# A change to a kernel

A Trainium2 kernel in Tile. Each change is traced through the code before it is run; then its result is given, and at the end why.

## The inputs

The reference program's inputs, by name, type and shape:

~~~text
L0_attn_x: float32 [2, 1024, 512]
L0_attn_Wq: float32 [512, 512]
L0_attn_bq: float32 [512]
L0_attn_Wk: float32 [128, 512]
L0_attn_bk: float32 [128]
L0_attn_Wv: float32 [128, 512]
L0_attn_bv: float32 [128]
L0_attn_Wo: float32 [512, 512]
L0_attn_bo: float32 [512]
L0_ffn_gate_w: float32 [1408, 512]
L0_ffn_up_w: float32 [1408, 512]
L0_ffn_down_w: float32 [512, 1408]
L0_ffn_gate_s: float32 [1408]
L0_ffn_up_s: float32 [1408]
L0_ffn_down_s: float32 [512]
~~~

## The kernel

This version passes the check below.

~~~python
import math
import concourse.bass as bass
import concourse.tile as tile
from concourse import mybir
from concourse.masks import make_identity
F32 = mybir.dt.float32
AF = mybir.ActivationFunctionType
ALU = mybir.AluOpType
AX = mybir.AxisListType
PSUM = bass.MemoryType.PSUM
P = 128
B, T, D = 2, 1024, 512
HQ, HKV, HD = 32, 8, 16
G = HQ // HKV
E = 32
INTER = 1408
NT = T // P
NC = D // P
NF = INTER // P
W = D + 2 * HKV * HD
QK = D + HKV * HD
KV = D + HKV * HD
HALF = 512
NH = T // HALF
TH = HALF // P
SCALE = 1.0 / math.sqrt(HD)
EPS = 1e-5
TB = 512
NB = B * T // TB
TBT = TB // P
def attn_ffn_kernel(tc, x, wqkv, bqkv, wo, bo, rope, wg, wu, wd, gs, us, ds, out):
    nc = tc.nc
    def pool(name, bufs=1, **kw):
        return tc.alloc_tile_pool(name=name, bufs=bufs, **kw)
    base = pool("base")
    ident = base.tile([P, P], F32, name="ident")
    make_identity(nc, ident)
    epst = base.tile([P, 1], F32, name="epst")
    nc.vector.memset(epst, EPS)
    xr = []
    for b in range(B):
        xr_b = base.tile([P, NT, D], F32, name=f"xr{b}")
        xr.append(xr_b)
    dsb = base.tile([P, D], F32, name="dsb")
    gst = base.tile([P, NF], F32, name="gst")
    ust = base.tile([P, NF], F32, name="ust")
    ap1 = pool("ap1")
    ap2 = pool("ap2", 2)
    ap3 = pool("ap3", 3)
    qp1 = pool("qp1", side="right")
    qp2 = pool("qp2", 2, side="right")
    ps_a = pool("ps_a", 3, space=PSUM)
    ps_b = pool("ps_b", 3, space=PSUM)
    ps_v = pool("ps_v", 1, space=PSUM)
    ps_t = pool("ps_t", 1, space=PSUM)
    def load_x(b, t0, t1):
        nc.sync.dma_start(
            out=xr[b][:, t0:t1, :],
            in_=x[b, t0 * P : t1 * P, :].rearrange("(t p) d -> p t d", p=P),
        )
    wqkv_sb = qp1.tile([P, NC, W], F32, name="wqkv_sb")
    bqkv_sb = qp1.tile([P, W], F32, name="bqkv_sb")
    rope_sb = qp1.tile([P, NT, 2, HD], F32, name="rope_sb")
    rows = [qp1.tile([P, NT, W], F32, name=f"rows{b}") for b in range(B)]
    wo_sb = ap1.tile([P, NC, D], F32, name="wo_sb")
    bo_sb = ap1.tile([P, D], F32, name="bo_sb")
    load_x(0, 0, 1)
    for c in range(NC):
        nc.sync.dma_start(out=wqkv_sb[:, c, :], in_=wqkv[:, c, :])
    nc.sync.dma_start(out=bqkv_sb, in_=bqkv.to_broadcast([P, W]))
    nc.sync.dma_start(out=rope_sb, in_=rope)
    load_x(0, 1, 4)
    load_x(0, 4, 8)
    load_x(1, 0, 4)
    load_x(1, 4, 8)
    nc.sync.dma_start(out=wo_sb, in_=wo)
    nc.sync.dma_start(out=bo_sb, in_=bo.to_broadcast([P, D]))
    nc.sync.dma_start(out=dsb, in_=ds.to_broadcast([P, D]))
    nc.sync.dma_start(out=gst, in_=gs)
    nc.sync.dma_start(out=ust, in_=us)
    ka = ap1.tile([P, NT, G, E], F32, name="ka")
    nc.gpsimd.memset(ka, 1.0)
    qas, vas = [], []
    for i in range(2):
        qa = ap1.tile([P, NT, G, E], F32, name=f"qa{i}")
        nc.gpsimd.memset(qa, 0.0)
        qas.append(qa)
    for i in range(3):
        va = ap1.tile([P, NT, E], F32, name=f"va{i}")
        nc.gpsimd.memset(va, 1.0)
        vas.append(va)
    def transposed(src, dst):
        pt = ps_t.tile([P, 4, P], F32, tag="pt", name="pt")
        for c in range(4):
            nc.tensor.transpose(pt[:, c, :], src(c), ident)
        nc.scalar.copy(dst, pt)
    XT, AT = {}, {}
    def qkv_turn(b, t):
        XT[b, t] = qp2.tile([P, NC, P], F32, tag="xT", name="xT")
        transposed(lambda c: xr[b][:, t, c * P : (c + 1) * P], XT[b, t])
    def qkv(b, t):
        xT = XT.pop((b, t))
        raw = qp2.tile([P, W], F32, tag="raw", name="raw")
        for n0, n1 in ((0, D), (D, W)):
            pq = ps_a.tile([P, HALF], F32, tag="pa", name="pq")
            for c in range(NC):
                nc.tensor.matmul(
                    pq[:, 0 : n1 - n0],
                    xT[:, c, :],
                    wqkv_sb[:, c, n0:n1],
                    start=c == 0,
                    stop=c == NC - 1,
                )
            nc.vector.tensor_tensor(raw[:, n0:n1], pq[:, 0 : n1 - n0], bqkv_sb[:, n0:n1], ALU.add)
        nh = HQ + HKV
        heads = raw[:, 0:QK].rearrange("p (h d) -> p h d", d=HD)
        r1 = qp1.tile([P, nh, HD], F32, tag="r1", name="r1")
        r2 = qp1.tile([P, nh, HD], F32, tag="r2", name="r2")
        h2 = HD // 2
        nc.gpsimd.tensor_tensor(
            r1, heads, rope_sb[:, t, 0:1, :].to_broadcast([P, nh, HD]), ALU.mult
        )
        for to, fr in ((0, h2), (h2, 0)):
            nc.gpsimd.tensor_tensor(
                r2[:, :, to : to + h2],
                heads[:, :, fr : fr + h2],
                rope_sb[:, t, 1:2, to : to + h2].to_broadcast([P, nh, h2]),
                ALU.mult,
            )
        nc.gpsimd.tensor_tensor(
            rows[b][:, t, 0:QK],
            r1.rearrange("p h d -> p (h d)"),
            r2.rearrange("p h d -> p (h d)"),
            ALU.add,
        )
        nc.gpsimd.tensor_copy(rows[b][:, t, KV:W], raw[:, KV:W])
    units = [(b, g) for b in range(B) for g in range(HKV)]
    KT, QT, QBT, MX = {}, {}, {}, {}
    def prep_copies(u):
        b, g = units[u]
        nc.gpsimd.tensor_copy(
            ka[:, :, :, 0:HD],
            rows[b][:, :, D + g * HD : D + (g + 1) * HD].unsqueeze(2).to_broadcast([P, NT, G, HD]),
        )
        nc.gpsimd.tensor_copy(
            qas[u % 2][:, :, :, 0:HD],
            rows[b][:, :, g * G * HD : (g + 1) * G * HD].rearrange("p t (j d) -> p t j d", d=HD),
        )
        nc.gpsimd.tensor_copy(
            vas[u % 3][:, :, 0:HD], rows[b][:, :, KV + g * HD : KV + (g + 1) * HD]
        )
        KT[u] = ap3.tile([P, T], F32, tag="KT", name=f"KT{u}")
        QT[u] = ap2.tile([P, T], F32, tag="QT", name=f"QT{u}")
    def turned(rows_of, to, half):
        transposed(
            lambda c: rows_of[:, half * TH + c, :, :].rearrange("p j e -> p (j e)"),
            to[:, half * HALF : (half + 1) * HALF].rearrange("p (c n) -> p c n", n=P),
        )
    def max_pair(u, s, heads):
        t, half = divmod(s, NH)
        if u not in MX:
            MX[u] = ap2.tile([P, NT, G, NH], F32, tag="mx", name=f"mx{u}")
        made = []
        for j in heads:
            pa = ps_a.tile([P, HALF], F32, tag="pa", name="pa")
            nc.tensor.matmul(
                pa,
                QT[u][j * E : j * E + HD, t * P : (t + 1) * P],
                KT[u][j * E : j * E + HD, half * HALF : (half + 1) * HALF],
                start=True,
                stop=True,
            )
            made.append((j, pa))
        for j, pa in made:
            nc.vector.tensor_reduce(MX[u][:, t, j, half : half + 1], pa, AX.X, ALU.max)
    def max_rows(u, half):
        if half == 0:
            QBT[u] = ap2.tile([P, T], F32, tag="QBT", name=f"QBT{u}")
        ts = slice(half * TH, (half + 1) * TH)
        nc.vector.tensor_reduce(
            qas[u % 2][:, ts, :, HD], MX[u][:, ts, :, :], AX.X, ALU.max, negate=True
        )
    def exp_pair(u, s, heads, prob):
        qh, kc = divmod(s, NT)
        made = []
        for j in heads:
            pb = ps_b.tile([P, HALF], F32, tag="pb", name="pb")
            r = slice(j * E, j * E + HD + 1)
            nc.tensor.matmul(
                pb,
                KT[u][r, kc * P : (kc + 1) * P],
                QBT[u][r, qh * HALF : (qh + 1) * HALF],
                start=True,
                stop=True,
            )
            made.append((j, pb))
        for j, pb in made:
            nc.scalar.activation(prob[:, j, :], pb, AF.Exp, scale=SCALE)
    PV = {}
    def av(u, s, prob):
        qh, kc = divmod(s, NT)
        if kc == 0:
            PV[u, qh] = ps_v.tile([P, HALF], F32, tag="pv", name="pv")
        for j in range(G):
            nc.tensor.matmul(
                PV[u, qh][j * E : (j + 1) * E, :],
                vas[u % 3][:, kc, :],
                prob[:, j, :],
                start=kc == 0,
                stop=kc == NT - 1,
            )
        if kc == NT - 1:
            o = ap2.tile([P, HALF], F32, tag="o", name="o")
            nc.vector.tensor_copy(o, PV.pop((u, qh)))
            PV["o"] = (u, qh, o)
    ATT = {}
    def normalise():
        u, qh, o = PV.pop("o")
        b, g = units[u]
        if b not in ATT:
            ATT[b] = ap1.tile([P, NT, D], F32, tag="att", name=f"att{b}")
        pt = ps_t.tile([P, TH, P], F32, tag="pt", name="pt")
        for c in range(TH):
            nc.tensor.transpose(pt[:, c, :], o[:, c * P : (c + 1) * P], ident)
        pt = pt.rearrange("p c (j e) -> p c j e", e=E)
        rec = ap2.tile([P, TH, G], F32, tag="rec", name="rec")
        nc.vector.reciprocal(rec, pt[:, :, :, HD])
        nc.vector.tensor_tensor(
            ATT[b][:, qh * TH : (qh + 1) * TH, g * G * HD : (g + 1) * G * HD].rearrange(
                "p c (j d) -> p c j d", d=HD
            ),
            pt[:, :, :, 0:HD],
            rec.unsqueeze(3).to_broadcast([P, TH, G, HD]),
            ALU.mult,
        )
    def stats(mv_t, row, p):
        st = p.tile([P, 6], F32, tag="st", name="st")
        nc.vector.bn_stats(st, row)
        nc.vector.bn_aggr(mv_t, st)
    def rstd(mv, p, n):
        sd = p.tile([P, n], F32, tag="sd", name="sd")
        nc.scalar.activation(sd, mv[:, :, 1], AF.Sqrt, bias=epst)
        rs = p.tile([P, n], F32, tag="rs", name="rs")
        nc.vector.reciprocal(rs, sd)
        return rs
    MV = {}
    def residual_bias(b):
        nc.gpsimd.tensor_tensor(
            xr[b], xr[b], bo_sb.unsqueeze(1).to_broadcast([P, NT, D]), ALU.add
        )
    def project_turn(b, t):
        AT[b, t] = ap2.tile([P, NC, P], F32, tag="attT", name="attT")
        transposed(lambda c: ATT[b][:, t, c * P : (c + 1) * P], AT[b, t])
    def project(b, t):
        if b not in MV:
            MV[b] = ap2.tile([P, NT, 2], F32, tag="mv", name=f"mv{b}")
        attT = AT.pop((b, t))
        py = ps_a.tile([P, D], F32, tag="pa", name="py")
        for c in range(NC):
            nc.tensor.matmul(py, attT[:, c, :], wo_sb[:, c, :], start=c == 0, stop=c == NC - 1)
        nc.vector.tensor_tensor(xr[b][:, t, :], py, xr[b][:, t, :], ALU.add)
        stats(MV[b][:, t, :], xr[b][:, t, :], ap2)
    def norm1(b):
        rs = rstd(MV[b], ap2, NT)
        for t in range(NT):
            nc.vector.tensor_scalar(
                xr[b][:, t, :],
                xr[b][:, t, :],
                MV[b][:, t, 0:1],
                rs[:, t : t + 1],
                ALU.subtract,
                ALU.mult,
            )
    n_units = len(units)
    n_steps = NH * NT
    beside = {}
    def at(u, s, *calls):
        n = u * n_steps + s
        beside.setdefault(n, []).extend(calls)
    for u in range(n_units):
        if u:
            at(u, 0, lambda u=u: max_rows(u, 1))
            at(u, 1, normalise)
            at(u, 2, lambda u=u: turned(qas[u % 2], QBT[u], 1))
        at(u, 10, normalise)
        if u + 1 < n_units:
            at(u, NT, lambda u=u: max_rows(u + 1, 0))
            at(u, NT + 3, lambda u=u: turned(qas[(u + 1) % 2], QBT[u + 1], 0))
        if u + 2 < n_units:
            at(u, NT + 2, lambda u=u: prep_copies(u + 2))
            for half in range(NH):
                at(u, NT + 4 + 2 * half, lambda u=u, half=half: turned(ka, KT[u + 2], half))
                at(
                    u,
                    NT + 5 + 2 * half,
                    lambda u=u, half=half: turned(qas[u % 2], QT[u + 2], half),
                )
    for b in range(1, B):
        for t in range(NT):
            u, s = (b - 1) * HKV + 2 + t // 2, (3, 6)[t % 2]
            at(u, s, lambda b=b, t=t: qkv_turn(b, t))
            at(u, s + 1, lambda b=b, t=t: qkv(b, t))
        at((b - 1) * HKV + 6, 3, lambda b=b: residual_bias(b))
        for t in range(NT):
            at(b * HKV, t + 1, lambda b=b, t=t: project_turn(b - 1, t))
            at(b * HKV, t + 2, lambda b=b, t=t: project(b - 1, t))
        at(b * HKV, NT + 3, lambda b=b: norm1(b - 1))
    order = tc.manual_schedule()
    order.__enter__()
    qkv_turn(0, 0)
    for t in range(NT):
        if t + 1 < NT:
            qkv_turn(0, t + 1)
        qkv(0, t)
    residual_bias(0)
    for u in (0, 1):
        prep_copies(u)
        for half in range(NH):
            turned(ka, KT[u], half)
            turned(qas[u], QT[u], half)
        if u == 0:
            for s in range(n_steps):
                for heads in ((0, 1), (2, 3)):
                    max_pair(0, s, heads)
            for half in range(NH):
                max_rows(0, half)
                turned(qas[0], QBT[0], half)
    fp = wg_sb = wu_sb = None
    late = None
    for u in range(n_units):
        for s in range(n_steps):
            prob = ap2.tile([P, G, HALF], F32, tag="prob", name="prob")
            for i in range(2):
                exp_pair(u, s, (2 * i, 2 * i + 1), prob)
                if u + 1 < n_units:
                    max_pair(u + 1, s, (2 - 2 * i, 3 - 2 * i))
            if late is not None:
                av(*late)
            late = (u, s, prob)
            for f in beside.get(u * n_steps + s, ()):
                f()
        if u == n_units - 3:
            qp2.release()
            qp1.release()
            fp = pool("fp", side="right")
            wg_sb = fp.tile([P, NC, INTER], F32, name="wg_sb")
            wu_sb = fp.tile([P, NC, INTER], F32, name="wu_sb")
            for c in range(NC):
                nc.sync.dma_start(out=wg_sb[:, c, :], in_=wg[:, c, :])
                nc.sync.dma_start(out=wu_sb[:, c, :], in_=wu[:, c, :])
    av(*late)
    normalise()
    project_turn(B - 1, 0)
    for t in range(NT):
        if t + 1 < NT:
            project_turn(B - 1, t + 1)
        project(B - 1, t)
    norm1(B - 1)
    order.__exit__(None, None, None)
    for p in (ps_t, ps_v, ps_b, ps_a, ap3, ap2, ap1):
        p.release()
    fp1 = pool("fp1")
    fp2 = pool("fp2", 2)
    ps_g = pool("ps_g", 2, space=PSUM)
    ps_u = pool("ps_u", 2, space=PSUM)
    ps_d = pool("ps_d", 2, space=PSUM)
    ps_x = pool("ps_x", 2, space=PSUM)
    wd_sb = fp1.tile([P, NF, D], F32, name="wd_sb")
    nc.sync.dma_start(out=wd_sb, in_=wd)
    def tokens(n, t):
        i = n * TBT + t
        return xr[i // NT][:, i % NT, :]
    def ffn_in(n):
        x1T = fp2.tile([P, NC, TB], F32, tag="x1T", name="x1T")
        for t in range(TBT):
            px = ps_x.tile([P, NC, P], F32, tag="px", name="px")
            for c in range(NC):
                nc.tensor.transpose(px[:, c, :], tokens(n, t)[:, c * P : (c + 1) * P], ident)
            nc.vector.tensor_copy(x1T[:, :, t * P : (t + 1) * P], px)
        return x1T
    def ffn_hidden(x1T, h, f):
        pg = ps_g.tile([P, TB], F32, tag="pg", name="pg")
        pu = ps_u.tile([P, TB], F32, tag="pu", name="pu")
        for w, p in ((wg_sb, pg), (wu_sb, pu)):
            for c in range(NC):
                nc.tensor.matmul(
                    p, w[:, c, f * P : (f + 1) * P], x1T[:, c, :], start=c == 0, stop=c == NC - 1
                )
        sg = fp2.tile([P, TB], F32, tag="sg", name="sg")
        nc.scalar.activation(sg, pg, AF.Sigmoid, scale=gst[:, f : f + 1])
        gg = fp2.tile([P, TB], F32, tag="gg", name="gg")
        nc.vector.scalar_tensor_tensor(gg, pg, gst[:, f : f + 1], sg, ALU.mult, ALU.mult)
        nc.vector.scalar_tensor_tensor(h[:, f, :], pu, ust[:, f : f + 1], gg, ALU.mult, ALU.mult)
    def ffn_out(n, h):
        mv = fp2.tile([P, TBT, 2], F32, tag="mv2", name="mv2")
        for t in range(TBT):
            pd = ps_d.tile([P, D], F32, tag="pd", name="pd")
            for f in range(NF):
                nc.tensor.matmul(
                    pd, h[:, f, t * P : (t + 1) * P], wd_sb[:, f, :], start=f == 0, stop=f == NF - 1
                )
            y = fp2.tile([P, D], F32, tag="y", name="y")
            nc.vector.tensor_tensor(y, pd, dsb, ALU.mult)
            nc.vector.tensor_tensor(tokens(n, t), y, tokens(n, t), ALU.add)
            stats(mv[:, t, :], tokens(n, t), fp2)
        rs = rstd(mv, fp2, TBT)
        for t in range(TBT):
            yo = fp2.tile([P, D], F32, tag="yo", name="yo")
            nc.vector.tensor_scalar(
                yo, tokens(n, t), mv[:, t, 0:1], rs[:, t : t + 1], ALU.subtract, ALU.mult
            )
            i = n * TBT + t
            nc.sync.dma_start(out=out[i // NT, (i % NT) * P : (i % NT + 1) * P, :], in_=yo)
    before = None
    x1T = ffn_in(0)
    for n in range(NB):
        h = fp2.tile([P, NF, TB], F32, tag="h", name="h")
        for f in range(NF):
            ffn_hidden(x1T, h, f)
            if f == 1 and before is not None:
                ffn_out(*before)
        before = (n, h)
        if n + 1 < NB:
            x1T = ffn_in(n + 1)
    ffn_out(*before)
    for p in (ps_x, ps_d, ps_u, ps_g, fp2, fp1, fp, base):
        p.release()
def _laid_out(i):
    import numpy as np
    def chunks(w):
        wt = np.asarray(w).T
        return np.ascontiguousarray(wt.reshape(-1, P, wt.shape[1]).transpose(1, 0, 2))
    qkv = [np.asarray(i[f"L0_attn_{k}"]) for k in ("Wq", "Wk", "Wv")]
    bias = [np.asarray(i[f"L0_attn_{k}"]) for k in ("bq", "bk", "bv")]
    inv = (1.0 / np.float32(10000.0) ** (np.arange(0, HD, 2, dtype=np.float32) / np.float32(HD))).astype(
        np.float32
    )
    ang = np.arange(T, dtype=np.float32)[:, None] * inv[None, :]
    cos, sin = np.cos(ang), np.sin(ang)
    rope = np.stack([np.concatenate([cos, cos], 1), np.concatenate([-sin, sin], 1)], 1)
    rope = rope.astype(np.float32).reshape(NT, P, 2, HD).transpose(1, 0, 2, 3)
    return {
        "x": np.asarray(i["L0_attn_x"]),
        "wqkv": chunks(np.concatenate(qkv, 0)),
        "bqkv": np.concatenate(bias)[None, :],
        "wo": chunks(i["L0_attn_Wo"]),
        "bo": np.asarray(i["L0_attn_bo"])[None, :],
        "rope": rope,
        "wg": chunks(i["L0_ffn_gate_w"]),
        "wu": chunks(i["L0_ffn_up_w"]),
        "wd": chunks(i["L0_ffn_down_w"]),
        "gs": np.asarray(i["L0_ffn_gate_s"]).reshape(NF, P).T,
        "us": np.asarray(i["L0_ffn_up_s"]).reshape(NF, P).T,
        "ds": np.asarray(i["L0_ffn_down_s"])[None, :],
    }
def kernel(**inputs):
    import numpy as np
    import concourse.bacc as bacc
    from concourse.bass_utils import run_bass_kernel_spmd
    nc = bacc.Bacc("TRN2", target_bir_lowering=False, num_devices=1)
    arrays, args = {}, []
    for name, a in _laid_out(inputs).items():
        a = np.ascontiguousarray(a)
        arrays[f"in_{name}_dram"] = a
        args.append(
            nc.dram_tensor(f"in_{name}_dram", a.shape, mybir.dt.from_np(a.dtype), kind="ExternalInput").ap()
        )
    args.append(nc.dram_tensor("out_0_dram", (B, T, D), F32, kind="ExternalOutput").ap())
    with tile.TileContext(nc) as tc:
        attn_ffn_kernel(tc, *args)
    r = run_bass_kernel_spmd(nc, [arrays], core_ids=[0])
    return r.results[0]["out_0_dram"]
~~~

## The check

Each version is built for the chip and then run in the instruction-level simulator with its race detector on. The run must end, and the outputs must be finite and agree with the reference within bounds. A version can fail by a data race, a semaphore race, a deadlock, NaN or inf, wrong values, a read of memory that it has not written, or a refusal by the build. The simulator fills memory that was never written with NaN and refuses most reads of bytes that still belong to an earlier tile. Tile gives a tile its slot at its first write; tiles of one tag take their slots in the order in which the code first writes them, while other ready work may be reordered; a deadlock over slots is found when the kernel is built.

## Change 1, to the kernel above

~~~diff
--- before.py
+++ after.py
@@ -4,10 +4,12 @@
 from concourse import mybir
 from concourse.masks import make_identity
 F32 = mybir.dt.float32
+F32R = mybir.dt.float32r
 AF = mybir.ActivationFunctionType
 ALU = mybir.AluOpType
 AX = mybir.AxisListType
 PSUM = bass.MemoryType.PSUM
+DRAM = bass.MemoryType.DRAM
 P = 128
 B, T, D = 2, 1024, 512
 HQ, HKV, HD = 32, 8, 16
@@ -44,6 +46,7 @@
     dsb = base.tile([P, D], F32, name="dsb")
     gst = base.tile([P, NF], F32, name="gst")
     ust = base.tile([P, NF], F32, name="ust")
+    dram = pool("dram", space=DRAM)
     ap1 = pool("ap1")
     ap2 = pool("ap2", 2)
     ap3 = pool("ap3", 3)
@@ -61,7 +64,6 @@
     wqkv_sb = qp1.tile([P, NC, W], F32, name="wqkv_sb")
     bqkv_sb = qp1.tile([P, W], F32, name="bqkv_sb")
     rope_sb = qp1.tile([P, NT, 2, HD], F32, name="rope_sb")
-    rows = [qp1.tile([P, NT, W], F32, name=f"rows{b}") for b in range(B)]
     wo_sb = ap1.tile([P, NC, D], F32, name="wo_sb")
     bo_sb = ap1.tile([P, D], F32, name="bo_sb")
     load_x(0, 0, 1)
@@ -78,17 +80,21 @@
     nc.sync.dma_start(out=dsb, in_=ds.to_broadcast([P, D]))
     nc.sync.dma_start(out=gst, in_=gs)
     nc.sync.dma_start(out=ust, in_=us)
-    ka = ap1.tile([P, NT, G, E], F32, name="ka")
-    nc.gpsimd.memset(ka, 1.0)
-    qas, vas = [], []
-    for i in range(2):
-        qa = ap1.tile([P, NT, G, E], F32, name=f"qa{i}")
-        nc.gpsimd.memset(qa, 0.0)
-        qas.append(qa)
-    for i in range(3):
-        va = ap1.tile([P, NT, E], F32, name=f"va{i}")
+    qkT = []
+    for b in range(B):
+        qkT_b = dram.tile([2, QK, T], F32, name=f"qkT{b}")
+        qkT.append(qkT_b)
+    vas, mts = [], []
+    for b in range(B):
+        va = ap1.tile([P, NT, HKV, E], F32, name=f"va{b}")
         nc.gpsimd.memset(va, 1.0)
         vas.append(va)
+    ones = ap1.tile([P, P], F32R, name="ones")
+    nc.gpsimd.memset(ones.bitcast(F32), 1.0)
+    for i in range(2):
+        mt = ap1.tile([P, T], F32R, name=f"mt{i}")
+        nc.gpsimd.memset(mt.bitcast(F32), 0.0)
+        mts.append(mt)
     def transposed(src, dst):
         pt = ps_t.tile([P, 4, P], F32, tag="pt", name="pt")
         for c in range(4):
@@ -127,84 +133,115 @@
                 rope_sb[:, t, 1:2, to : to + h2].to_broadcast([P, nh, h2]),
                 ALU.mult,
             )
+        if t % TH == 0:
+            RW[b, t // TH] = qp1.tile([P, TH, QK], F32, tag="rows", name="rows")
         nc.gpsimd.tensor_tensor(
-            rows[b][:, t, 0:QK],
+            RW[b, t // TH][:, t % TH, :],
             r1.rearrange("p h d -> p (h d)"),
             r2.rearrange("p h d -> p (h d)"),
             ALU.add,
         )
-        nc.gpsimd.tensor_copy(rows[b][:, t, KV:W], raw[:, KV:W])
+        nc.gpsimd.tensor_copy(
+            vas[b][:, t, :, 0:HD], raw[:, KV:W].rearrange("p (g d) -> p g d", d=HD)
+        )
+    RW = {}
+    def qk_turn(b, half, c):
+        rows = RW[b, half]
+        pt = ps_t.tile([P, TH, P], F32, tag="pt", name="pt")
+        for t in range(TH):
+            nc.tensor.transpose(pt[:, t, :], rows[:, t, c * P : (c + 1) * P], ident)
+        pt = pt.rearrange("p t n -> p (t n)")
+        hi = qp2.tile([P, HALF], F32R, tag="hi", name="hi")
+        lo = qp2.tile([P, HALF], F32R, tag="lo", name="lo")
+        nc.scalar.copy(hi, pt)
+        nc.vector.tensor_tensor(lo, pt, hi.bitcast(F32), ALU.subtract)
+        for i, x in enumerate((hi, lo)):
+            nc.sync.dma_start(
+                out=qkT[b][i, c * P : (c + 1) * P, half * HALF : (half + 1) * HALF],
+                in_=x.bitcast(F32),
+            )
     units = [(b, g) for b in range(B) for g in range(HKV)]
-    KT, QT, QBT, MX = {}, {}, {}, {}
-    def prep_copies(u):
+    KS, QH, QL, MX, MM = {}, {}, {}, {}, {}
+    def prep(u):
         b, g = units[u]
-        nc.gpsimd.tensor_copy(
-            ka[:, :, :, 0:HD],
-            rows[b][:, :, D + g * HD : D + (g + 1) * HD].unsqueeze(2).to_broadcast([P, NT, G, HD]),
-        )
-        nc.gpsimd.tensor_copy(
-            qas[u % 2][:, :, :, 0:HD],
-            rows[b][:, :, g * G * HD : (g + 1) * G * HD].rearrange("p t (j d) -> p t j d", d=HD),
-        )
-        nc.gpsimd.tensor_copy(
-            vas[u % 3][:, :, 0:HD], rows[b][:, :, KV + g * HD : KV + (g + 1) * HD]
-        )
-        KT[u] = ap3.tile([P, T], F32, tag="KT", name=f"KT{u}")
-        QT[u] = ap2.tile([P, T], F32, tag="QT", name=f"QT{u}")
-    def turned(rows_of, to, half):
-        transposed(
-            lambda c: rows_of[:, half * TH + c, :, :].rearrange("p j e -> p (j e)"),
-            to[:, half * HALF : (half + 1) * HALF].rearrange("p (c n) -> p c n", n=P),
-        )
-    def max_pair(u, s, heads):
+        KS[u] = ap3.tile([P, T], F32R, tag="KS", name=f"KS{u}")
+        QH[u] = ap3.tile([P, T], F32R, tag="QH", name=f"QH{u}")
+        QL[u] = ap3.tile([P, T], F32R, tag="QL", name=f"QL{u}")
+        for j in range(G):
+            for r in range(2):
+                to = slice(j * E + r * HD, j * E + (r + 1) * HD)
+                h = (g * G + j) * HD
+                for x, src in (
+                    (KS[u], qkT[b][r, D + g * HD : D + (g + 1) * HD, :]),
+                    (QH[u], qkT[b][0, h : h + HD, :]),
+                    (QL[u], qkT[b][1, h : h + HD, :]),
+                ):
+                    nc.sync.dma_start(out=x[to, :].bitcast(F32), in_=src)
+    PA, PB = {}, {}
+    def max_pass(u, s, j, i):
         t, half = divmod(s, NH)
         if u not in MX:
             MX[u] = ap2.tile([P, NT, G, NH], F32, tag="mx", name=f"mx{u}")
-        made = []
-        for j in heads:
-            pa = ps_a.tile([P, HALF], F32, tag="pa", name="pa")
-            nc.tensor.matmul(
-                pa,
-                QT[u][j * E : j * E + HD, t * P : (t + 1) * P],
-                KT[u][j * E : j * E + HD, half * HALF : (half + 1) * HALF],
-                start=True,
-                stop=True,
-            )
-            made.append((j, pa))
-        for j, pa in made:
-            nc.vector.tensor_reduce(MX[u][:, t, j, half : half + 1], pa, AX.X, ALU.max)
-    def max_rows(u, half):
-        if half == 0:
-            QBT[u] = ap2.tile([P, T], F32, tag="QBT", name=f"QBT{u}")
+        r = slice(j * E, (j + 1) * E)
+        if i == 0:
+            PA[j] = ps_a.tile([P, HALF], F32, tag="pa", name="pa")
+        nc.tensor.matmul(
+            PA[j],
+            (QH, QL)[i][u][r, t * P : (t + 1) * P],
+            KS[u][r, half * HALF : (half + 1) * HALF],
+            start=i == 0,
+            stop=i == 1,
+        )
+        if i == 1:
+            nc.vector.tensor_reduce(MX[u][:, t, j, half : half + 1], PA.pop(j), AX.X, ALU.max)
+    def max_halves(u, half):
+        neg = ap2.tile([P, TH, G], F32, tag="neg", name="neg")
         ts = slice(half * TH, (half + 1) * TH)
-        nc.vector.tensor_reduce(
-            qas[u % 2][:, ts, :, HD], MX[u][:, ts, :, :], AX.X, ALU.max, negate=True
-        )
-    def exp_pair(u, s, heads, prob):
+        nc.vector.tensor_reduce(neg, MX[u][:, ts, :, :], AX.X, ALU.max, negate=True)
+        MM[u, half] = ap2.tile([P, G, 2, TH], F32R, tag="mm", name="mm")
+        hi, lo = (MM[u, half][:, :, i, :].rearrange("p j t -> p t j") for i in range(2))
+        nc.gpsimd.tensor_copy(hi, neg)
+        nc.gpsimd.tensor_tensor(lo, neg, hi.bitcast(F32), ALU.subtract)
+    def max_turn(u, half):
+        mm = MM.pop((u, half)).bitcast(F32).rearrange("p j i t -> p (j i t)")
+        pt = ps_t.tile([P, HALF], F32, tag="pt", name="pt")
+        nc.tensor.transpose(pt[0:E, 0:P], mm, ident)
+        mr = ap2.tile([E, P], F32R, tag="mr", name="mr")
+        nc.scalar.copy(mr, pt[0:E, 0:P])
+        for j in range(G):
+            for i in range(2):
+                r = (j * 2 + i) * TH
+                nc.sync.dma_start(
+                    out=mts[u % 2][
+                        j * E + i : j * E + i + 1, half * HALF : (half + 1) * HALF
+                    ].bitcast(F32).rearrange("o (t n) -> o t n", n=P),
+                    in_=mr[r : r + TH, :].bitcast(F32),
+                )
+    def exp_pass(u, s, j, i, prob):
         qh, kc = divmod(s, NT)
-        made = []
-        for j in heads:
-            pb = ps_b.tile([P, HALF], F32, tag="pb", name="pb")
-            r = slice(j * E, j * E + HD + 1)
-            nc.tensor.matmul(
-                pb,
-                KT[u][r, kc * P : (kc + 1) * P],
-                QBT[u][r, qh * HALF : (qh + 1) * HALF],
-                start=True,
-                stop=True,
-            )
-            made.append((j, pb))
-        for j, pb in made:
-            nc.scalar.activation(prob[:, j, :], pb, AF.Exp, scale=SCALE)
+        r = slice(j * E, (j + 1) * E)
+        q = slice(qh * HALF, (qh + 1) * HALF)
+        if i == 0:
+            PB[j] = ps_b.tile([P, HALF], F32, tag="pb", name="pb")
+        nc.tensor.matmul(
+            PB[j],
+            ones[r, :] if i == 2 else KS[u][r, kc * P : (kc + 1) * P],
+            (QH[u], QL[u], mts[u % 2])[i][r, q],
+            start=i == 0,
+            stop=i == 2,
+        )
+        if i == 2:
+            nc.scalar.activation(prob[:, j, :], PB.pop(j), AF.Exp, scale=SCALE)
     PV = {}
     def av(u, s, prob):
+        b, g = units[u]
         qh, kc = divmod(s, NT)
         if kc == 0:
             PV[u, qh] = ps_v.tile([P, HALF], F32, tag="pv", name="pv")
         for j in range(G):
             nc.tensor.matmul(
                 PV[u, qh][j * E : (j + 1) * E, :],
-                vas[u % 3][:, kc, :],
+                vas[b][:, kc, g, :],
                 prob[:, j, :],
                 start=kc == 0,
                 stop=kc == NT - 1,
@@ -279,28 +316,25 @@
         beside.setdefault(n, []).extend(calls)
     for u in range(n_units):
         if u:
-            at(u, 0, lambda u=u: max_rows(u, 1))
+            at(u, 0, lambda u=u: max_halves(u, 1))
             at(u, 1, normalise)
-            at(u, 2, lambda u=u: turned(qas[u % 2], QBT[u], 1))
+            at(u, 2, lambda u=u: max_turn(u, 1))
         at(u, 10, normalise)
         if u + 1 < n_units:
-            at(u, NT, lambda u=u: max_rows(u + 1, 0))
-            at(u, NT + 3, lambda u=u: turned(qas[(u + 1) % 2], QBT[u + 1], 0))
+            at(u, NT, lambda u=u: max_halves(u + 1, 0))
+            at(u, NT + 3, lambda u=u: max_turn(u + 1, 0))
         if u + 2 < n_units:
-            at(u, NT + 2, lambda u=u: prep_copies(u + 2))
-            for half in range(NH):
-                at(u, NT + 4 + 2 * half, lambda u=u, half=half: turned(ka, KT[u + 2], half))
-                at(
-                    u,
-                    NT + 5 + 2 * half,
-                    lambda u=u, half=half: turned(qas[u % 2], QT[u + 2], half),
-                )
+            at(u, 2, lambda u=u: prep(u + 2))
     for b in range(1, B):
+        u0 = (b - 1) * HKV
         for t in range(NT):
-            u, s = (b - 1) * HKV + 2 + t // 2, (3, 6)[t % 2]
-            at(u, s, lambda b=b, t=t: qkv_turn(b, t))
-            at(u, s + 1, lambda b=b, t=t: qkv(b, t))
-        at((b - 1) * HKV + 6, 3, lambda b=b: residual_bias(b))
+            u, n = ((u0 + 1 + t // 2, 3 + 3 * (t % 2)), (u0 + 4, 3 * (t - TH) + 2))[t // TH]
+            at(u, n, lambda b=b, t=t: qkv_turn(b, t))
+            at(u, n + 1, lambda b=b, t=t: qkv(b, t))
+        for half in range(NH):
+            for c in range(QK // P):
+                at(u0 + 3 + 2 * half, 3 + c, lambda b=b, half=half, c=c: qk_turn(b, half, c))
+        at(u0 + 6, 3, lambda b=b: residual_bias(b))
         for t in range(NT):
             at(b * HKV, t + 1, lambda b=b, t=t: project_turn(b - 1, t))
             at(b * HKV, t + 2, lambda b=b, t=t: project(b - 1, t))
@@ -312,28 +346,33 @@
         if t + 1 < NT:
             qkv_turn(0, t + 1)
         qkv(0, t)
+        if t % TH == TH - 1:
+            for c in range(QK // P):
+                qk_turn(0, t // TH, c)
     residual_bias(0)
-    for u in (0, 1):
-        prep_copies(u)
-        for half in range(NH):
-            turned(ka, KT[u], half)
-            turned(qas[u], QT[u], half)
-        if u == 0:
-            for s in range(n_steps):
-                for heads in ((0, 1), (2, 3)):
-                    max_pair(0, s, heads)
-            for half in range(NH):
-                max_rows(0, half)
-                turned(qas[0], QBT[0], half)
+    prep(0)
+    prep(1)
+    for s in range(n_steps):
+        for j, i in ((0, 0), (1, 0), (0, 1), (1, 1), (2, 0), (3, 0), (2, 1), (3, 1)):
+            max_pass(0, s, j, i)
+    for half in range(NH):
+        max_halves(0, half)
+        max_turn(0, half)
+    passes = (
+        "B0 B2 A3 B2 A1 B2 A1 B3 B1 B0 B1 B0 B3 A2 A0 B3 A2 A3 A0 B1"
+    ).split()
     fp = wg_sb = wu_sb = None
     late = None
     for u in range(n_units):
         for s in range(n_steps):
             prob = ap2.tile([P, G, HALF], F32, tag="prob", name="prob")
-            for i in range(2):
-                exp_pair(u, s, (2 * i, 2 * i + 1), prob)
-                if u + 1 < n_units:
-                    max_pair(u + 1, s, (2 - 2 * i, 3 - 2 * i))
+            done = {}
+            for x in passes:
+                i = done[x] = done.get(x, -1) + 1
+                if x[0] == "B":
+                    exp_pass(u, s, int(x[1]), i, prob)
+                elif u + 1 < n_units:
+                    max_pass(u + 1, s, int(x[1]), i)
             if late is not None:
                 av(*late)
             late = (u, s, prob)
@@ -357,7 +396,7 @@
         project(B - 1, t)
     norm1(B - 1)
     order.__exit__(None, None, None)
-    for p in (ps_t, ps_v, ps_b, ps_a, ap3, ap2, ap1):
+    for p in (ps_t, ps_v, ps_b, ps_a, ap3, ap2, ap1, dram):
         p.release()
     fp1 = pool("fp1")
     fp2 = pool("fp2", 2)
~~~

### Trace

1. The hunks, in order.
   - `F32R` and `DRAM` are named, and pool `dram` is added.
   - `rows0/rows1`, `ka` and `qas` go. `vas` becomes one `[P, NT, HKV, E]` tile per batch. `ones` and two `mts` (F32R) come in, with DRAM tiles `qkT0/1` of `[2, 640, 1024]`.
   - `qkv` writes `RW[b, half]` (qp1 tag "rows", one slot) and `vas[b]`. `qk_turn` transposes, splits hi/lo and stores to `qkT`.
   - `prep` fills KS, QH and QL (ap3, three slots each) by 24 DMAs. `max_pass` uses two matmuls, `exp_pass` three.
   - `max_halves` and `max_turn` put the negated maxima into `mts`.
   - The `beside` schedule, the prologue, `passes` and the release list change.

2. Do the counts in `passes` close every group? B0 is at places 1, 10, 12; B1 at 9, 11, 20; B2 at 2, 4, 6; B3 at 8, 13, 16. A0 is at 15, 19; A1 at 5, 7; A2 at 14, 17; A3 at 3, 18. Each B gets i=0,1,2 and each A i=0,1, so `start=i == 0` and the stop flags match.

3. PSUM slots: ps_a 3, ps_b 3, ps_v 1, ps_t 1, eight banks. In B order, B0 and B2 open, B2 ends at place 6, B3 opens at 8, B1 at 9. Live then are B0, B3, B1, so three slots suffice if B1 takes B2's. For A: A3 and A1 open, A1 ends at 7, A2 opens at 14, A0 at 15; live are A3, A2, A0. Would a strict rotation give A0 the slot of A3, which closes only at 18? Tile allocates from a free pool, so A1's freed slot serves. The exp of B2 and the reduction of A1 are emitted before the reuse, so no wait points forward. All groups close by the step's end, so `pq` and `py` find ps_a free.

4. Row tiles: head j reads partitions 32j to 32j+31. Each open group has its own bank, so two row tiles never write one bank together, which the Trainium skill's PSUM page marks as a collision. A bank changes row tile only after its ACT or DVE reader.

5. Arithmetic: KS rows 0–15 of a head hold K hi and 16–31 K lo; QH and QL repeat in both halves. The two passes give (Khi+Klo)(Qhi+Qlo). The third, with `ones`, adds the two nonzero `mts` rows, hi and lo of the negated maximum. A rounding error there is constant per query and also enters the sum column, so it cancels.

6. Are all rows written before they are read? `to` covers 32j+16r to 32j+16r+15 for j 0..3, r 0..1: all 128 partitions. `ones` and `mts` are memset whole. `vas[b]` is memset to 1 and columns 0:16 replaced, so column `HD` keeps the ones.

7. Index map of `max_turn`: `mm` flattens to (j, i, t), so row `(j * 2 + i) * TH + t`, column p. Last trip j=3, i=1: r=28, rows 28:32 go to partition 97 of `mts`, 512 columns as t by n. That is token order. The destination is `[1, 4, 128]` and the source `[4, 128]`: would the builder reject the extra unit dimension? Element counts agree, the partition is dim 0 on both sides, and no later dim steps partitions, the case the DMA page warns about. Whether equal ranks are demanded is not shown by the printed lines; this stays a build risk.

8. `rows` has one slot of 4·640·4 = 10240 bytes. Batch 0: after t=3, five `qk_turn` calls read it, then t=4 takes the slot. Batch 1: `qkv` t=0..3 at (1,4), (1,7), (2,4), (2,7); turns of half 0 at (3,3..7); t=4..7 at (4,3), (4,6), (4,9), (4,12); turns of half 1 at (5,3..7); `prep(8)` at (6,2). The order holds. `residual_bias(1)` at (6,3) follows the last turn of x at (4,11).

9. DRAM round trip: stores and loads both go out on SP, and the DMA page says the same queue does not order a read behind a write. `qkT` is a pool tile, so its accesses are traced as read-after-write and Tile puts the completion wait in. That closes it.

10. `mts[u % 2]`: `max_turn(u+1, 0)` at (u,11) writes the other parity, last read by unit u-1. `max_turn(u, 1)` at (u,2) writes columns 512:1024, first read at s=8. `max_halves(u+1, 0)` at (u,8) needs t 0..3, finished at s=7; `max_halves(u, 1)` at (u,0) needs t 4..7, finished at (u-1,15). Both are in time.

11. KS ring: `prep(u+2)` at (u,2) reuses unit u-1's slot, whose last exp matmul is at (u-1,15). Units u and u+1 hold the other two. SP waits only on earlier-emitted work, the late `wg` loads included, so no cycle arises.

12. Operands: `hi` and `lo` are written as F32R by ACT and DVE; the subtraction has one PSUM input. Gpsimd touches only SBUF (`neg`, `mm`). DMAs go through `bitcast(F32)` on each F32R side, avoiding the cast that the DMA page reserves to gpsimd. Both matmul operands are F32R. A builder check on F32R bytes landed by an F32 DMA cannot be seen here.

13. Space: base about 35.4 kB, ap1 51.7, ap2 26.9, ap3 36.9, qp1 31.7, qp2 18.4; roughly 201 kB, or 196 KiB, against about 208 KiB. `fp` needs 45056 bytes against 50176 released. It fits.

14. Weighing: no ordering, slot or value fault was found. The riskiest new access is the load of `qkT` after its stores, closed by `qkT` being a Tile-tracked tile from `dram.tile`. What remains is a build refusal over the rank of the `mts` DMA or over F32R bytes. The forecast is a pass.

Verdict before the run: it passes the check (chance of passing: 77 in 100).

### Result

The version passed the check. It also gave the right result on a Trainium2 chip.

## Why change 1 passed

A near version deadlocked:

~~~text
DeadlockException: Deadlock detected!
Tile pa_524 (needed by I-525, InstMatmult from kernel.py::188) is waiting for a slot of tag 'pa' (without tag= or offset=, a tile's tag is its name) of pool 'ps_a' (bufs=3); all of that tag's slots are held by pa_518, pa_520, pa_522.
If the tiles on a line above must be live at the same time, raise bufs= for their tag or give some of them another tag.
  line 509, in kernel: with tile.TileContext(nc) as tc:
~~~

From that version to this one:

~~~diff
--- before.py
+++ after.py
@@ -354,7 +354,6 @@
     prep(1)
     for s in range(n_steps):
-        for i in range(2):
-            for j in range(G):
-                max_pass(0, s, j, i)
+        for j, i in ((0, 0), (1, 0), (0, 1), (1, 1), (2, 0), (3, 0), (2, 1), (3, 1)):
+            max_pass(0, s, j, i)
     for half in range(NH):
         max_halves(0, half)
~~~

The place where the near version breaks is the prologue's `for j, i in ((0, 0), (1, 0), (0, 1), (1, 1), (2, 0), (3, 0), (2, 1), (3, 1))`. `max_pass` takes a `pa` tile when `i == 0`, and the reduction that is its last reader is emitted only when `i == 1`. In the printed order heads 0 and 1 open and close before 2 and 3 open, so at most two tiles are live against the three slots of `ps_a`.

The near version ran `for i in range(2)` outside `for j in range(G)`: four first passes open four tiles before any second pass. The message matches: `pa_524` waits while `pa_518`, `pa_520`, `pa_522` hold all slots with bufs=3. That these are the tiles of heads 3 and 0, 1, 2 in the first trip is likely; the message names no heads. The holders' second matmuls stand behind the blocked one in the manual order, so no slot frees.

The same limit binds `passes`: A1 closes at its second place before A2 and A0 open, so A3, A2, A0 are the most live at once; for B, B2 closes before B3 and B1 open. The deciding rule is the slot count in the code, confirmed by the message.

The trace in hindsight. The forecast was right. Step 3 decided it for the steady loop: it counts at most three live tiles in each of ps_a and ps_b, and the recount agrees. It covers only `passes`; no step counts the prologue's `max_pass` loop, the place where the near version deadlocked. The "no cycle arises" of step 11 speaks of the waits of SP, not of PSUM slots, so it does not cover that loop.

Recounted: 201100 bytes in all; 45056 needed by `fp` against 50176 released; last row r=28 and partition 97.

The pass settles step 7's doubt about `[1, 4, 128]` against `[4, 128]` and step 12's doubt about F32R bytes landed by an F32 DMA: the build accepts both. The correct chip result covers this version only.

To carry over. When one matmul per tile becomes a group of passes under a manual order, count in every loop that issues them, the prologue included, how many tiles of the tag are open at once at most, and compare with bufs.
